# A change to a kernel

A Trainium2 kernel in raw Bass. Each change is traced through the code before it is run; then its result is given, and at the end why.

## The inputs

The reference program's inputs, by name, type and shape:

~~~text
L0_attn_x: float32 [2, 2048, 256]
L0_attn_w_attn: float32 [256, 768]
L0_attn_w_proj: float32 [256, 256]
L0_attn_lambda_q1: float32 [8]
L0_attn_lambda_q2: float32 [8]
L0_attn_lambda_k1: float32 [8]
L0_attn_lambda_k2: float32 [8]
L0_attn_gamma: float32 [16]
L0_ffn_gate_w: float32 [8, 256]
L0_ffn_beta: float32 [8]
L0_ffn_gate_proj_w: float32 [8, 256, 512]
L0_ffn_up_proj_w: float32 [8, 256, 512]
L0_ffn_down_proj_w: float32 [8, 512, 256]
L0_ffn_shared_gate_w: float32 [1, 256, 512]
L0_ffn_shared_up_w: float32 [1, 256, 512]
L0_ffn_shared_down_w: float32 [1, 512, 256]
L1_attn_in_proj_w: float32 [1024, 256]
L1_attn_conv_w: float32 [512, 1, 4]
L1_attn_conv_b: float32 [512]
L1_attn_x_proj_w: float32 [48, 512]
L1_attn_dt_proj_w: float32 [512, 16]
L1_attn_dt_proj_b: float32 [512]
L1_attn_A_log: float32 [512, 16]
L1_attn_D_skip: float32 [512]
L1_attn_out_proj_w: float32 [256, 512]
L1_ffn_k0: bool [512, 1024]
L1_ffn_k1: bool [1024, 1024]
L1_ffn_k2: bool [1024, 256]
L1_ffn_s0: float32 []
L1_ffn_s1: float32 []
L1_ffn_s2: float32 []
~~~

## The kernel

This version passes the check below. Parts that the changes do not touch are left out, as marked.

~~~python
import numpy as np
import concourse.bass as bass
from concourse import mybir
from contextlib import ExitStack
F32 = mybir.dt.float32
BF16 = mybir.dt.bfloat16
F16 = mybir.dt.float16
U32 = mybir.dt.uint32
U8 = mybir.dt.uint8
ACT = mybir.ActivationFunctionType
ALU = mybir.AluOpType
AX = mybir.AxisListType
P = 128
BATCH, T, D = 2, 2048, 256
N = BATCH * T
BLK = 512
NBLK = N // BLK
BPB = T // BLK
# ... lines 19 to 21 left out
HEADS, HD = 16, 8
VD = 2 * HD
# ... lines 24 to 26 left out
CREDIT = 1
LAMBDA_INIT = 0.2
NEG = -1e30
ST_T = T // P
NH = BATCH * HEADS
VW = 32
OC = VD + 1
DI = 512
CT = DI // P
NS = 16
# ... lines 37 to 43 left out
REG = N + P
RT = (2 * N + E * (P - 1)) // P + 1
# ... lines 46 to 48 left out
def credited(ctx, nc, sems, name):
    sems.append(ctx.enter_context(nc.semaphore(name)))
    return sems[-1]
class Chain:
    def __init__(self, eng, sem, per_turn=0):
        self.eng, self.sem, self.per, self.n, self.base = eng, sem, per_turn, 0, 0
    def turn(self, base):
        self.base, self.n = base, 0
    def mark(self, ins):
        ins.then_inc(self.sem, 1)
        self.n += 1
    def wait(self):
        self.eng.wait_ge(self.sem, self.base + self.n + CREDIT)
    def after(self, ins):
        self.mark(ins)
        self.wait()
    def end(self):
        assert self.n == self.per, (self.n, self.per)
def phase_norm_qkv(nc, io, keep, dram):
    with ExitStack() as ctx:
        sb = lambda name, shape, dt=F32: ctx.enter_context(nc.sbuf_tensor(name, shape, dt))
        ps = lambda name, shape, dt=F32: ctx.enter_context(nc.psum_tensor(name, shape, dt))
        sems = []
        sem = lambda name: credited(ctx, nc, sems, name)
# ... lines 73 to 88 left out
        before = sb("before", [P, P])
# ... lines 90 to 113 left out
        count = sb("count", [P, E])
# ... lines 115 to 144 left out
        scattered = ctx.enter_context(nc.semaphore("a_scattered"))
# ... lines 146 to 167 left out
        block = ctx.enter_context(nc.Block())
# ... lines 169 to 172 left out
        def _(sp):
            for s in sems:
# ... lines 175 to 178 left out
            sp.dma_start(beta[:], io["beta"].partition_broadcast(P)).then_inc(gate_in, 16)
# ... lines 180 to 183 left out
            def load(b):
                sp.wait_ge(xn_ready, b + CREDIT)
                sp.dma_start(x[:], x_blk[b]).then_inc(x_in, 16)
            def store(n, f):
# ... lines 188 to 190 left out
                rows = dram["q" if f < 2 else "k"]
# ... lines 192 to 208 left out
            for e in range(E):
                row = sp.value_load(tail[0:1, e:e + 1], min_val=e * REG, max_val=e * REG + N)
                sp.dma_start(dram["rows"][bass.ds(row, P), :], zeros[:]).then_inc(tail_out, 16)
# ... lines 212 to 218 left out
        def _(pool):
            c = Chain(pool, pchain)
            c.after(pool.memset(keep["ident"][:], 0.0))
            c.after(pool.affine_select(out=keep["ident"][:], in_=keep["ident"][:], compare_op=ALU.not_equal, fill=1.0,
                                       base=0, pattern=[[-1, P]], channel_multiplier=1))
            c.mark(pool.iota(iota_u[:, 0:E], pattern=[[1, E]], base=0, channel_multiplier=0))
            c.mark(pool.iota(iota_u[:, E:E + NT], pattern=[[P, NT]], base=0, channel_multiplier=0))
            c.mark(pool.iota(iota_u[:, E + NT:], pattern=[[1, RT]], base=0, channel_multiplier=0))
            c.wait()
            pool.tensor_copy(iota_f[:], iota_u[:]).then_inc(iota_ready, 1)
            c.mark(pool.memset(zeros[:], 0.0))
            c.mark(pool.memset(before[:], 1.0))
            c.after(pool.memset(ones[:], 1.0))
            pool.affine_select(out=before[:], in_=before[:], compare_op=ALU.is_gt, fill=0.0, base=0,
                               pattern=[[1, P]], channel_multiplier=-1).then_inc(consts, 1)
            for n in range(NBLK):
                pool.wait_ge(slot_ready, n + 1 + CREDIT)
                for k in range(2):
                    for j in range(TPB):
                        pool.indirect_dma_start(dram["rows"], bass.IndirectOffsetOnAxis(slot[n % 2][:, k, j:j + 1], 0),
                                                xn[n % 2][:, j, :], None).then_inc(scattered, 16)
                pool.wait_ge(scattered, 16 * 2 * TPB * (n + 1))
        @block.vector
        def _(dve):
            c = Chain(dve, dchain)
            def statistics(n):
# ... lines 245 to 247 left out
                c.wait()
# ... lines 249 to 251 left out
                c.wait()
                dve.tensor_scalar(rstd[:], mv[:, :, 1], EPS, None, ALU.add).then_inc(stats_ready, 1)
# ... lines 254 to 263 left out
            def choose(n):
# ... lines 265 to 270 left out
                c.wait()
# ... lines 272 to 274 left out
                c.wait()
# ... lines 276 to 280 left out
                c.wait()
# ... lines 282 to 300 left out
            def place_rows(n):
# ... lines 302 to 308 left out
                c.wait()
# ... lines 310 to 326 left out
            def tables():
# ... lines 328 to 332 left out
                c.wait()
# ... lines 334 to 346 left out
                c.wait()
# ... lines 348 to 355 left out
                c.wait()
# ... lines 357 to 388 left out
        def _(act):
# ... lines 390 to 457 left out
        def _(pe):
# ... lines 459 to 543 left out
def phase_experts(nc, io, keep, dram):
    with ExitStack() as ctx:
        sb = lambda name, shape, dt=F32: ctx.enter_context(nc.sbuf_tensor(name, shape, dt))
        ps = lambda name, shape, dt=F32: ctx.enter_context(nc.psum_tensor(name, shape, dt))
# ... lines 548 to 553 stand in the diff
        h = sb("h", [P, 2, M])
        hT = sb("hT", [P, 2, MT, P])
        y = sb("y", [P, 2, D])
# ... lines 557 to 563 left out
        xT_ready = sem("m_xT_ready")
        gu_done, sg_ready, h_ready = sem("m_gu_done"), sem("m_sg_ready"), sem("m_h_ready")
# ... lines 566 to 571 stand in the diff
            for i in range(first, lo):
                step(i, i % 2)
            with eng.Fori(0, (hi - lo) // 2) as j:
                for s in range(2):
                    step(2 * j + lo + s, s)
            for i in range(hi, last + 1):
                step(i, i % 2)
        def known(i, lo, hi=RT):
            return not isinstance(i, int) or lo <= i < hi
        def at(table, i):
            return table[:, i:i + 1] if isinstance(i, int) else table[:, bass.ds(i, 1)]
        def half(i, s):
# ... lines 584 to 590 stand in the diff
                if known(i, 2):
                    sp.wait_ge(x_turned, i - 1 + CREDIT)
                sp.dma_start(x[:, s], dram["rows"][bass.ds(row, P), :]).then_inc(x_in[s], 16)
            def store(i, s):
                sp.wait_ge(y_ready, i + 1 + CREDIT)
                rows = slice(N + i * P, N + (i + 1) * P) if isinstance(i, int) else bass.ds(i * P + N, P)
                sp.dma_start(dram["y"][rows, :], y[:, s]).then_inc(y_out[s], 16)
            def step(i, s):
                if known(i + 1, 0):
# ... lines 600 to 608 stand in the diff
                if known(i, 0):
                    act.wait_ge(gu_done, i + 1 + CREDIT)
                    if known(i, 2):
                        act.wait_ge(h_ready, i - 1 + CREDIT)
                    act.activation(sg[:, s], psG[:, s], ACT.Silu).then_inc(sg_ready, 1)
                if known(i - 1, 0):
                    act.wait_ge(h_turned, i + CREDIT)
                    if known(i - 1, 2):
                        act.wait_ge(d_done, i - 2 + CREDIT)
                    act.copy(hT[:, 1 - s].rearrange("p m t -> p (m t)"), psH[:, 1 - s].rearrange("p m t -> p (m t)"))\
                       .then_inc(hT_ready, 1)
            steps(act, step, 0, RT)
        @block.vector
        def _(dve):
            def step(i, s):
                if known(i + 1, 0):
                    dve.wait_ge(x_turned, i + 2 + CREDIT)
                    if known(i + 1, 2):
                        dve.wait_ge(gu_done, i + CREDIT)
                    dve.tensor_copy(xT[:, 1 - s], psX[:]).then_inc(xT_ready, 1)
                if known(i, 0):
                    dve.wait_ge(sg_ready, i + 1 + CREDIT)
                    if known(i, 2):
                        dve.wait_ge(h_turned, i - 1 + CREDIT)
                    dve.tensor_tensor(h[:, s], sg[:, s], psU[:, s], ALU.mult).then_inc(h_ready, 1)
                if known(i - 2, 0):
                    dve.wait_ge(d_done, i - 1 + CREDIT)
# ... lines 636 to 641 stand in the diff
            pe.wait_ge(keep["moe_w"], 16 * 3 * E)
            def turn_x(i, s):
                pe.wait_ge(x_in[s], 16 * half(i, s) + 16 + CREDIT)
                if known(i, 1):
                    pe.wait_ge(xT_ready, i + CREDIT)
                for k in range(KD):
                    ins = pe.transpose(psX[:, k], x[:, s, k * P:(k + 1) * P], keep["ident"][:])
                ins.then_inc(x_turned, 1)
            def step(i, s):
                if known(i, 0):
                    e = pe.value_load(at(keep["table"][0:1, 0], i), min_val=0, max_val=E - 1)
                    pe.wait_ge(xT_ready, i + 1 + CREDIT)
                    if known(i, 2):
                        pe.wait_ge(h_ready, i - 1 + CREDIT)
                    for w, dst in ((keep["wg"], psG), (keep["wu"], psU)):
                        for k in range(KD):
                            ins = pe.matmul(dst[:, s], xT[:, s, k], w[:, bass.ds(e, 1), k].rearrange("p o m -> p (o m)"),
                                            start=(k == 0), stop=(k == KD - 1))
                    ins.then_inc(gu_done, 1)
                if known(i + 1, 0):
                    turn_x(i + 1, 1 - s)
                if known(i - 2, 0):
                    e = pe.value_load(at(keep["table"][0:1, 0], i - 2), min_val=0, max_val=E - 1)
                    pe.wait_ge(hT_ready, i - 1 + CREDIT)
                    if known(i - 2, 1):
                        pe.wait_ge(y_ready, i - 2 + CREDIT)
                    for m in range(MT):
                        ins = pe.matmul(psY[:], hT[:, s, m], keep["wd"][:, bass.ds(e, 1), m].rearrange("p o d -> p (o d)"),
                                        start=(m == 0), stop=(m == MT - 1))
                    ins.then_inc(d_done, 1)
                if known(i - 1, 0):
                    pe.wait_ge(h_ready, i + CREDIT)
                    if known(i - 1, 2):
                        pe.wait_ge(hT_ready, i - 2 + CREDIT)
                    for m in range(MT):
                        ins = pe.transpose(psH[:, 1 - s, m], h[:, 1 - s, m * P:(m + 1) * P], keep["ident"][:])
                    ins.then_inc(h_turned, 1)
            steps(pe, step, -1, RT + 1)
# ... lines 680 to 693 left out
def later_loads(io, keep):
# ... lines 695 to 707 left out
    for i in range(2):
        for p in range(CT // 2):
            rows = slice(DI + p * 2 * P + i * P, DI + p * 2 * P + (i + 1) * P)
# ... lines 711 to 717 left out
    for n, name in enumerate(("conv_b", "dt_b", "D_skip")):
        for c in range(CT):
            got.append((keep["vec"][:, n, c:c + 1], io[name][c * P:(c + 1) * P].unsqueeze(1)))
    for n, name in enumerate(("s0", "s1", "s2")):
        got.append((keep["scal"][:, n:n + 1], io[name].partition_broadcast(P)))
    for g in range(P // VD):
        got.append((keep["gamma"][g * VD:(g + 1) * VD, :], io["gamma"].unsqueeze(1)))
    return got
def phase_attention(nc, io, keep, dram):
    with ExitStack() as ctx:
        sb = lambda name, shape, dt=F32: ctx.enter_context(nc.sbuf_tensor(name, shape, dt))
        ps = lambda name, shape, dt=F32: ctx.enter_context(nc.psum_tensor(name, shape, dt))
        sems = []
        sem = lambda name: credited(ctx, nc, sems, name)
        STEPS, ITEMS = score_steps(), max_items()
# ... lines 733 to 735 left out
        RING = 4
# ... lines 737 to 743 left out
        LAST = [max(k for k, s in enumerate(STEPS) if s[0] == c) for c in range(BPB)]
        DIAG = [k for k, (c, st, off, first) in enumerate(STEPS) if st >= TPB * c]
        MIX = 3
        GATHER, MIX_AT = TPB * 3 + 1, TPB * 6 + 1
        HALF = P // 2
# ... lines 749 to 756 stand in the diff
        nmax = sb("nmax", [P, 2 * ST_T])
# ... lines 758 to 766 stand in the diff
        rl = sb("rl", [P, ST_T])
        o1 = sb("o1", [P, ST_T, VD])
        o2 = sb("o2", [P, ST_T, VD])
        mix_x = [sb(f"mix_x{s}", [P, D]) for s in range(MIX)]
        mix_f = [sb(f"mix_f{s}", [P, D]) for s in range(MIX)]
# ... lines 772 to 793 stand in the diff
        prob_masked = sem("b_prob_masked")
        pv_done = sem("b_pv_done")
        ov_ready = sem("b_ov_ready")
        ring_full = sem("b_ring_full")
# ... lines 798 to 805 left out
        post_done = sem("b_post_done")
        mix_in = [sem(f"b_mix_in{s}") for s in range(MIX)]
# ... lines 808 to 813 stand in the diff
        v_rows = keep["v"][:].rearrange("p b h s d -> p (b h) s d")
        o_rows = keep["o"]
        def place_items():
            spans = [2 * (BLK - off) + 110 for c, st, off, first in STEPS]
            costs = [sum(w for i, ch, w in parts) + 100 for a, parts, masked in ITEMS]
            late, early, done = [[] for _ in STEPS], [[] for _ in STEPS], 0
            for x, cost in enumerate(costs):
# ... lines 821 to 825 left out
                (late if at >= 0 else early)[k].append(x)
            return late, early
# ... lines 828 to 832 left out
        def fills_at(g):
# ... lines 834 to 841 left out
            for m in (n - 1, n):
                for c in range(BPB):
                    if 0 <= m < NH and NSTEP * m + LAST[c] + FOLD == g:
                        got.append(("fold", m, c))
            return got
        FILLS = [fills_at(g) for g in range(END)]
        PLACE = {fill: at for at, fill in enumerate(START + [x for fills in FILLS for x in fills])}
        def freed(eng, fill):
            at = PLACE[fill]
# ... lines 851 to 856 left out
                    if 0 <= m < NH and NSTEP * m + LAST[c] + lag == g]
        @block.sync
# ... lines 859 to 867 stand in the diff
                    sp.wait_ge(scores_done, NSTEP * (n - RING + 1) + CREDIT)
                for a in range(2):
                    row, lo = 2 * n + a, HALF * a
                    sp.dma_start(qslab[u][lo:lo + 3 * HD, :], q_rows[row, 0].unsqueeze(0).to_broadcast([3, HD, T]))\
                      .then_inc(slab_in[u], 16)
                    sp.dma_start(qslab[u][lo + 3 * HD:lo + 5 * HD, :], q_rows[row, 1].unsqueeze(0).to_broadcast([2, HD, T]))\
                      .then_inc(slab_in[u], 16)
                    sp.dma_start(qslab[u][lo + 5 * HD:lo + 6 * HD, :], q_rows[row, 2]).then_inc(slab_in[u], 16)
                    for at, count in ((0, 3), (3, 2), (5, 1)):
                        sp.dma_start(kslab[u][lo + at * HD:lo + (at + count) * HD, :],
                                     k_rows[row, 0:count].rearrange("x d t -> (x d) t")).then_inc(slab_in[u], 16)
            def maxima(n):
                sp.wait_ge(mpart_ready, n + 1 + CREDIT)
                for a in range(2):
                    for x in range(3):
                        row = HALF * a + KM + x
                        sp.dma_start(qslab[n % RING][row:row + 1, :].rearrange("o (i t) -> o i t", t=P),
                                     mpart[a * ST_T:(a + 1) * ST_T, x, :]).then_inc(mrow_in, 16)
            tile_rows = lambda t, n: t[n * P:(n + 1) * P, :]
            def mix_load(n):
# ... lines 888 to 890 left out
                sp.dma_start(mix_f[n % MIX][:], tile_rows(dram["y"], n)).then_inc(mix_in[n % MIX], 16)
            def mix_store(n):
                sp.wait_ge(mix_step, 4 * (n + 1) + CREDIT)
                sp.dma_start(tile_rows(dram["xf"], n), mix_x[n % MIX][:]).then_inc(mix_out, 16)
                sp.wait_ge(mix_out, 16 * n + 16 + CREDIT)
            later = later_loads(io, keep)
# ... lines 897 to 904 stand in the diff
            for n in range(2, NH):
                load(n)
# ... lines 907 to 913 left out
            for n in range(NH - 3, NH):
                mix_store(n)
# ... lines 916 to 940 stand in the diff
                    pool.wait_ge(pv_done, NSTEP * (n - 1) + CREDIT)
                pool.tensor_copy(vaug[n % 2][:, :, 0:VD], v_rows[:, n]).then_inc(v_ready, 1)
# ... lines 943 to 954 left out
            def mask(n, k):
# ... lines 956 to 959 left out
                pool.affine_select(out=region, in_=region, compare_op=ALU.is_ge, fill=0.0, base=BLK * c + off - P * st,
                                   pattern=[[0, 2], [1, w]], channel_multiplier=-1).then_inc(prob_masked, 1)
            def combine(n):
                pool.wait_ge(rs_ready, n + 1 + CREDIT)
                pool.wait_ge(post_done, n + CREDIT)
                pool.tensor_tensor(o1[:], o[:, n % 2, :, 0, 0:VD], rs[:, :, 0:1].to_broadcast([P, ST_T, VD]), ALU.mult)\
                    .then_inc(pchain, 1)
                pool.tensor_tensor(o2[:], o[:, n % 2, :, 1, 0:VD], rl[:].unsqueeze(2).to_broadcast([P, ST_T, VD]),
                                   ALU.mult).then_inc(pchain, 1)
                pool.wait_ge(pchain, 2 * n + 2 + CREDIT)
                pool.tensor_tensor(o_rows[:, n], o1[:], o2[:], ALU.subtract).then_inc(post_done, 1)
            def gather(n):
                if n >= 2:
                    pool.wait_ge(mix_step, 4 * (n - 1) + CREDIT)
                for x in range(2):
                    at = x * TPB + n % TPB
                    pool.indirect_dma_start(routed[n % 2][:, x, :], None, dram["y"],
                                            bass.IndirectOffsetOnAxis(keep["yslot"][:, n // TPB, at:at + 1], 0))\
                        .then_inc(gathered[n % 2], 16)
            def mix(n, step):
                x, f, g = mix_x[n % MIX], mix_f[n % MIX], routed[n % 2]
                if step == 0:
                    pool.wait_ge(mix_in[n % MIX], 32 * (n // MIX + 1) + CREDIT)
                    pool.wait_ge(mix_step, 4 * n + CREDIT)
                    pool.tensor_tensor(mix_s[:], x[:], f[:], ALU.add).then_inc(mix_step, 1)
                elif step == 1:
                    pool.wait_ge(gathered[n % 2], 32 * (n // 2 + 1))
                    c = keep["c"][:, n // TPB].rearrange("p (x j) -> p x j", x=2)[:, :, n % TPB:n % TPB + 1]
                    pool.tensor_tensor(mix_w[:], g[:], c.to_broadcast([P, 2, D]), ALU.mult).then_inc(mix_step, 1)
                elif step == 2:
                    pool.wait_ge(mix_step, 4 * n + 2 + CREDIT)
                    pool.tensor_tensor(mix_s[:], mix_s[:], mix_w[:, 0], ALU.add).then_inc(mix_step, 1)
                else:
                    pool.wait_ge(mix_step, 4 * n + 3 + CREDIT)
                    pool.tensor_tensor(x[:], mix_s[:], mix_w[:, 1], ALU.add).then_inc(mix_step, 1)
# ... lines 995 to 997 left out
            for g in range(END):
# ... lines 999 to 1009 left out
                for m, c in sums_at(g, POST):
                    if c == BPB - 1:
# ... lines 1012 to 1019 stand in the diff
                if g >= BUFS:
                    act.wait_ge(pv_done, g - BUFS + 1 + CREDIT)
                act.activation(prob[g % BUFS][:, :, off:BLK], psS[g % 2][:, :, off:BLK], ACT.Exp).then_inc(prob_ready, 1)
            def copy_sum(n, c):
                act.wait_ge(pv_done, NSTEP * n + LAST[c] + 1 + CREDIT)
                act.copy(ov[c % 2][:], psV[:]).then_inc(ov_ready, 1)
            def copy_fold(n, c):
                at = PLACE[("fold", n, c)]
                act.wait_ge(ring_full, at + 1 + CREDIT)
                if n >= 2:
                    act.wait_ge(post_done, n - 1 + CREDIT)
                act.copy(o[:, n % 2, TPB * c:TPB * c + TPB].rearrange("p i a d -> p (i a d)"),
                         psR[at % BANKS][:, 0:TPB * 2 * OC]).then_inc(ring_free[at % BANKS], 1)
            def copy_max(n):
                at = PLACE[("turn", n, 0)]
                act.wait_ge(ring_full, at + 1 + CREDIT)
                act.wait_ge(mpart_ready, n + CREDIT)
                act.copy(mT[:], psR[at % BANKS][0:2 * ST_T, 0:P]).then_inc(ring_free[at % BANKS], 1)
            copy_max(0)
            for g in range(END):
                if g < TOTAL:
                    exponentials(g)
                for kind, n, c in FILLS[g]:
                    if kind == "fold":
                        copy_fold(n, c)
                    if kind == "turn":
                        copy_max(n)
                for n, c in sums_at(g, LAG):
                    copy_sum(n, c)
# ... lines 1049 to 1061 stand in the diff
                if u == 0:
# ... lines 1063 to 1069 stand in the diff
                count, lo = len(parts), BPB * i + ch
                at = PLACE[("max", n, x)]
                if x == 0 and n:
                    dve.wait_ge(nmax_ready, n + CREDIT)
                dve.wait_ge(ring_full, at + 1 + CREDIT)
                dve.tensor_reduce(pmax[:, a].rearrange("p i c -> p (i c)")[:, lo:lo + (count - 1) * NEXT + 1:NEXT],
                                  psR[at % BANKS][:, 0:count * w].rearrange("p (n w) -> p n w", w=w), AX.X, ALU.max)\
                   .then_inc(ring_free[at % BANKS], 1)
            def whole_max(n):
# ... lines 1079 to 1082 left out
                dve.tensor_reduce(nmax[:], pmax[:].rearrange("p a i c -> p (a i) c"), AX.X, ALU.max, negate=True)\
                   .then_inc(nmax_ready, 1)
            def weights(n):
                freed(dve, ("fold", n, BPB - 1))
# ... lines 1087 to 1089 left out
                dve.tensor_scalar(rl[:], rs[:, :, 1], lam[:, 1:2], None, ALU.mult).then_inc(rs_ready, 1)
# ... lines 1091 to 1097 left out
            for g in range(END):
                fills(FILLS[g])
                for n, c in sums_at(g, POST):
                    if c == BPB - 1:
# ... lines 1102 to 1108 stand in the diff
                    pe.wait_ge(ring_free[at % BANKS], at // BANKS + CREDIT)
                return psR[at % BANKS]
            def max_products(n, x):
                a, parts, masked = ITEMS[x]
                u, rows = n % RING, slice(HALF * a, HALF * a + KM)
                dst = take(("max", n, x))
                if x == 0:
                    pe.wait_ge(slab_in[u], 192 * (n // RING + 1) + CREDIT)
                for m, (i, ch, w) in enumerate(parts):
                    ins = pe.matmul(dst[:, m * w:(m + 1) * w], qslab[u][rows, i * P:(i + 1) * P],
                                    kslab[u][rows, ch * BLK:ch * BLK + w], start=(m == 0), stop=True,
# ... lines 1120 to 1122 left out
            def max_mask(n, x):
# ... lines 1124 to 1128 left out
                rows = slice(HALF * a, HALF * a + HALF)
                for part in range(2):
                    ins = pe.matmul(dst[:, :, w - P:w], ident_b[rows, part],
                                    mask_q[rows, part].unsqueeze(1).to_broadcast([HALF, len(parts), P]),
                                    start=False, stop=(part == 1), skip_group_check=True)
# ... lines 1134 to 1138 left out
            def fold_sum(n, c):
                pe.wait_ge(ov_ready, BPB * n + c + 1 + CREDIT)
                dst = take(("fold", n, c))
                for i in range(TPB):
                    ins = pe.matmul(dst[:, i * 2 * OC:(i + 1) * 2 * OC], ov[c % 2][:, i * P:(i + 1) * P],
# ... lines 1144 to 1154 left out
            def scores(g, order):
# ... lines 1156 to 1162 left out
                for a in order:
                    rows = slice(HALF * a, HALF * a + KS)
# ... lines 1165 to 1167 left out
            def value_products(g):
# ... lines 1169 to 1176 left out
                for a in range(2):
                    lo = (2 * a + st % 2) * VW
# ... lines 1179 to 1196 left out
def phase_project(nc, io, keep, dram):
    with ExitStack() as ctx:
        sb = lambda name, shape, dt=F32: ctx.enter_context(nc.sbuf_tensor(name, shape, dt))
        ps = lambda name, shape, dt=F32: ctx.enter_context(nc.psum_tensor(name, shape, dt))
        sems = []
        sem = lambda name: credited(ctx, nc, sems, name)
# ... lines 1203 to 1258 left out
        block = ctx.enter_context(nc.Block())
# ... lines 1260 to 1275 left out
        rows = lambda t, n: t[n * BLK:(n + 1) * BLK, :].rearrange("(j p) d -> p j d", p=P)
        @block.sync
        def _(sp):
            for s in sems + [keep["x_in"], keep["x1_in"]]:
                sp.sem_inc(s, CREDIT)
            def load(n):
                if n >= XF:
                    sp.wait_ge(x1_ready, n - XF + 1 + CREDIT)
                sp.dma_start(xf[n % XF][:], rows(dram["xf"], n)).then_inc(xf_in[n % XF], 16)
            for n in range(XF):
                load(n)
            for n in range(NBLK):
                sp.wait_ge(x1_ready, n + 1 + CREDIT)
                sp.dma_start(rows(dram["x1"], n), x1[n % 2][:]).then_inc(x1_out[n % 2], 16)
                if n + XF < NBLK:
                    load(n + XF)
                if n == 1:
                    sp.wait_ge(x1_out[0], 16 + CREDIT)
                    sp.dma_start(keep["x1"][:], rows(dram["x1"], 0)).then_inc(keep["x1_in"], 16)
                if n == 2:
                    sp.wait_ge(xnT_out[0], 16 + CREDIT)
                    sp.dma_start(keep["xT"][:], dram["xn2T"][:, :, 0:BLK].rearrange("k p t -> p k t"))\
                      .then_inc(keep["x_in"], 16)
            for s in range(2):
                sp.wait_ge(x1_out[s], 16 * (NBLK // 2) + CREDIT)
                sp.wait_ge(xnT_out[s], 16 * (NBLK // 2) + CREDIT)
        @block.gpsimd
        def _(pool):
            for n in range(NBLK):
                pool.wait_ge(ss_ready, n + CREDIT)
                ob = heads_of(n)
                pool.tensor_tensor(sq[:], ob, ob, ALU.mult).then_inc(sq_ready, 1)
        @block.scalar
        def _(act):
# ... lines 1310 to 1341 left out
            act.activation(a_exp[:], keep["a_log"][:], ACT.Exp).then_inc(a_exp_ready, 1)
            for x in range(4):
                copy_weight(x)
            for c in range(CT):
                for half in range(2):
                    rows = slice(P // 2 * half, P // 2 * (half + 1))
# ... lines 1348 to 1366 left out
        def _(dve):
            def head_squares(n):
                dve.wait_ge(sq_ready, n + 1 + CREDIT)
                dve.tensor_reduce(ss[:], sq[:], AX.X, ALU.add).then_inc(ss_ready, 1)
                dve.wait_ge(ss_ready, n + 1 + CREDIT)
                dve.tensor_scalar(var[:], ss[:], 1.0 / VD, EPS, ALU.mult, ALU.add).then_inc(var_ready, 1)
# ... lines 1373 to 1384 left out
            def residual(n):
# ... lines 1386 to 1390 left out
                dve.tensor_tensor(x1[n % 2][:], psO[n % 2][:], xf[n % XF][:], ALU.add).then_inc(x1_ready, 1)
# ... lines 1392 to 1402 left out
                dve.tensor_scalar(vare[:], mv[:, :, 1], EPS, None, ALU.add).then_inc(vare_ready, 1)
# ... lines 1404 to 1414 left out
            dve.tensor_scalar(wps[:], wp[:], gamma[:, 0:1], 1.0 - LAMBDA_INIT, ALU.mult, ALU.mult).then_inc(w_ready, 1)
# ... lines 1416 to 1422 left out
            dve.tensor_tensor(fac[:, 1:2], fac[:, 0:1], scal[:, 2:3], ALU.mult).then_inc(fac_ready, 1)
# ... lines 1424 to 1430 left out
            dve.tensor_scalar(keep["w0"][:], kd[:], sgn[:, 0:1], None, ALU.mult).then_inc(wchain, 1)
# ... lines 1432 to 1439 left out
        def _(pe):
            def turn_weight(x):
# ... lines 1442 to 1444 left out
                for m, raw in enumerate(parts):
                    rows = raw.shape[0]
# ... lines 1447 to 1486 left out
def phase_state_space(nc, io, keep, dram, out):
    with ExitStack() as ctx:
        sb = lambda name, shape, dt=F32: ctx.enter_context(nc.sbuf_tensor(name, shape, dt))
        ps = lambda name, shape, dt=F32: ctx.enter_context(nc.psum_tensor(name, shape, dt))
        sems = []
        sem = lambda name: credited(ctx, nc, sems, name)
# ... lines 1493 to 1495 left out
        SEG = NS * PAIR
# ... lines 1497 to 1502 left out
        HALF = P // 2
# ... lines 1504 to 1563 left out
        block = ctx.enter_context(nc.Block())
# ... lines 1565 to 1602 left out
        def places():
            got, count, until = {}, [0, 0], [0, 0]
# ... lines 1605 to 1620 left out
        def unit(g):
            blk, t = g // UNITS, g % UNITS
            pair, step = t // SEG, t % SEG
# ... lines 1624 to 1633 left out
        def _(sp):
            for s in sems:
# ... lines 1636 to 1664 left out
            for k in range(SPREADS):
                blk, step = k // (2 * NS), k % (2 * NS)
# ... lines 1667 to 1685 left out
        def _(pool):
# ... lines 1687 to 1689 left out
            for part in range(3):
                rows = slice(part * 2 * NS, (part + 1) * 2 * NS)
                ins = pool.affine_select(out=pick[rows], in_=pick[rows], compare_op=ALU.is_equal, fill=0.0, base=0,
                                         pattern=[[-1, 2 * NS]], channel_multiplier=1)
                c.after(ins) if part < 2 else c.mark(ins)
            def step_size(nb, c):
                pool.wait_ge(ln_ready, 2 * nb + c // PAIR + 1 + CREDIT)
                pool.tensor_tensor(dt_[:, c], dt_[:, c], cv[:, c % PAIR], ALU.add).then_inc(dt_ready, 1)
            def low_part(nb, kind, f):
# ... lines 1699 to 1702 left out
                hi, lo = (f1h, f1l) if kind == "l1" else (f2h, f2l)
                pool.tensor_tensor(lo[:, f], relu[:, x % 2], hi[:, f], ALU.subtract).then_inc(low_ready, 1)
# ... lines 1705 to 1707 left out
            def rest(nb, part):
                pool.wait_ge(xchain, 4 * nb + 2 * part + 1 + CREDIT)
# ... lines 1710 to 1713 left out
            def scaled_input(nb, c):
# ... lines 1715 to 1718 left out
                pool.tensor_tensor(dtx[:, c], dt_[:, c], xs[:, input_tile(nb, c)], ALU.mult).then_inc(dtx_ready, 1)
# ... lines 1720 to 1725 left out
            for g in range(ALL):
# ... lines 1727 to 1732 left out
                pool.tensor_tensor(hc[:, g % CR], h[:, g % HR], crep[:, g // PAIR % SPR], ALU.mult).then_inc(hc_ready, 1)
# ... lines 1734 to 1751 left out
        def _(act):
# ... lines 1753 to 1818 left out
            def log_exp(nb, pair):
                act.wait_ge(ab_ready, CT * nb + PAIR * (pair + 1) + CREDIT)
                act.activation(cv[:], cv[:], ACT.Exp, scale=-1.0).then_inc(ex_ready, 1)
# ... lines 1822 to 1835 left out
            def decay(g):
# ... lines 1837 to 1840 left out
                act.activation(a[:, g % AR], dt_[:, c], ACT.Exp, scale=a_neg[:, c, s:s + 1]).then_inc(a_ready, 1)
# ... lines 1842 to 1900 left out
        def _(dve):
# ... lines 1902 to 1909 left out
            def input_term(g):
# ... lines 1911 to 1916 left out
                dve.tensor_tensor(psU[g % 2][:], dtx[:, c], psX[g // PAIR % 2][:], ALU.mult).then_inc(u_ready, 1)
            def scan(g):
# ... lines 1919 to 1925 left out
                dve.tensor_tensor_scan(h[:, g % HR], a[:, g % AR], psU[g % 2][:],
                                       0.0 if blk % BPB == 0 else state[:, c, s:s + 1],
                                       ALU.mult, ALU.add).then_inc(h_ready, 1)
            def gate(nb, pair):
                dve.wait_ge(y_added, NS * (2 * nb + pair + 1) + CREDIT)
                dve.wait_ge(sz_ready, nb + 1 + CREDIT)
                for j in range(PAIR):
                    c = PAIR * pair + j
                    dve.tensor_tensor(sz[:, nb % 2, c], psY[j][:], sz[:, nb % 2, c], ALU.mult).then_inc(ys_ready, 1)
            def sign_out(nb, f):
# ... lines 1936 to 1939 left out
                dve.scalar_tensor_tensor(out=r[:, 2 * f:2 * f + 2].rearrange("p j d -> p (j d)"),
                                         in0=psW[s][:], scalar=fac[:, 1:2],
                                         in1=x1[:, 2 * f:2 * f + 2].rearrange("p j d -> p (j d)"),
                                         op0=ALU.mult, op1=ALU.add).then_inc(free[s], 1)
            def add_out(nb, j):
# ... lines 1945 to 1947 left out
                dve.tensor_tensor(r[:, 2 * j:2 * j + 2].rearrange("p j d -> p (j d)"), psW[s][:],
                                  r[:, 2 * j:2 * j + 2].rearrange("p j d -> p (j d)"), ALU.add).then_inc(free[s], 1)
# ... lines 1950 to 1978 left out
        def _(pe):
# ... lines 1980 to 2055 left out
            def add_states(k):
                blk, t, c, s = unit(PAIR * k)
                if s == 0:
                    pe.wait_ge(ys_ready, PAIR * (k // NS) + CREDIT)
                    for m in range(PAIR):
                        for half in range(2):
                            rows = slice(HALF * half, HALF * half + HALF)
# ... lines 2063 to 2065 left out
                for m in range(PAIR):
                    for half in range(2):
                        rows = slice(HALF * half, HALF * half + HALF)
# ... lines 2069 to 2075 left out
            for g in range(ALL):
# ... lines 2077 to 2080 left out
                for kind, e, lo, hi in PLAN[blk][t]:
                    if kind in ("xz", "cv", "xd", "dt"):
                        input_products(block_of(blk, kind, e), kind, e, lo, hi)
                    elif kind == "out":
                        out_products(blk - 1, e, lo, hi)
                    else:
                        sign_products(blk, kind, e, lo, hi)
# ... lines 2088 to 2093 left out
def build(nc, io, out):
    with ExitStack() as ctx:
        scratch = lambda name, shape, dt=F32: nc.dram_tensor(name, shape, dt, kind="Internal").ap()
        dram = {
            "rows": scratch("rows_d", [E * REG, D]),
            "y": scratch("y_d", [TT * P, D]),
            "q": scratch("q_d", [BATCH, 2 * HEADS, 3, HD, T], BF16),
            "k": scratch("k_d", [BATCH, 2 * HEADS, 3, HD, T], BF16),
# ... lines 2102 to 2106 left out
        sb = lambda c, name, shape, dt=F32: c.enter_context(nc.sbuf_tensor(name, shape, dt))
        far = lambda name, shape, dt=F32: ctx.enter_context(nc.sbuf_tensor(name, shape, dt, side="right"))
        keep = {
# ... lines 2110 to 2116 left out
            "later_in": ctx.enter_context(nc.semaphore("later_in")),
            "x_in": ctx.enter_context(nc.semaphore("d_x_in")),
# ... lines 2119 to 2124 stand in the diff
            keep["v"] = sb(attn, "v_all", [P, BATCH, HEADS, ST_T, VD])
            with ExitStack() as moe:
                keep["hot"] = sb(moe, "hot_all", [P, NBLK, 2, TPB, E])
                keep["slot"] = sb(moe, "slot_all", [P, NBLK, 2 * TPB])
                keep["table"] = sb(moe, "table", [P, 2, RT], I32)
                keep["wg"] = sb(moe, "wg", [P, NE, KD, M])
# ... lines 2131 to 2136 stand in the diff
            keep["raw_out"] = sb(attn, "raw_out", [P, KD, DI])
            keep["raw_x"] = sb(attn, "raw_x", [XD, DI])
            keep["raw_dt"] = sb(attn, "raw_dt", [P, CT, RANK])
            keep["k0"] = sb(attn, "k0", [P, 2 * KD, F1], U8)
            keep["k1"] = sb(attn, "k1", [P, FT, F1], U8)
            keep["k2"] = sb(attn, "k2", [P, FT, D], U8)
# ... lines 2143 to 2148 stand in the diff
            keep["wdtT"] = far("wdtT", [RANK, DI])
            keep["w0"] = far("w0", [P, KD, F1], F16)
# ... lines 2151 to 2156 left out
            phase_project(nc, io, keep, dram)
        phase_state_space(nc, io, keep, dram, out)
_SHORT = {
    "L0_attn_x": "x", "L0_attn_w_attn": "w_attn", "L0_attn_w_proj": "w_proj", "L0_attn_lambda_q1": "lq1",
    "L0_attn_lambda_q2": "lq2", "L0_attn_lambda_k1": "lk1", "L0_attn_lambda_k2": "lk2", "L0_attn_gamma": "gamma",
# ... lines 2162 to 2168 left out
def kernel(**inputs):
# ... lines 2170 to 2174 left out
    arrays, io = {}, {}
    for name, short in _SHORT.items():
# ... lines 2177 to 2180 left out
        io[short] = nc.dram_tensor(f"in_{name}_dram", a.shape, _mybir.dt.from_np(a.dtype), kind="ExternalInput").ap()
    io["x"] = io["x"].rearrange("b t d -> (b t) d")
    out = nc.dram_tensor("out_0_dram", (BATCH, T, D), _mybir.dt.float32, kind="ExternalOutput").ap()
# ... lines 2184 to 2186 left out
~~~

## The check

Each version is built for the chip and then run in the instruction-level simulator with its race detector on. The run must end, and the outputs must be finite and agree with the reference within bounds. A version can fail by a data race, a semaphore race, a deadlock, NaN or inf, wrong values, a read of memory that it has not written, or a refusal by the build. The simulator fills memory that was never written with NaN and refuses most reads of bytes that still belong to an earlier tile. The race detector takes semaphore waits and drains, with what follows from them, as order. Queue order serves between TensorE's matmuls and transposes, except in the row-tile case below; on another engine it does not order a compute instruction's write after an earlier compute instruction's read, whatever the distance. It also counts as data races, when nothing orders them, two engines on one PSUM bank and 32-partition quadrant, reads included; two matmuls from different row tiles of one tiling mode into one bank and quadrant; and two Pool instructions in which different Q7 cores both read or both write the same 16 partitions, the cores being counted from each operand's start partition. A wait on an engine's compute instruction covers its earlier compute instructions. Most reads of SBUF or PSUM bytes last written under another tensor's name are refused, padding included.

## Change 1, to the kernel above

~~~diff
--- before.py
+++ after.py
@@ -548,6 +548,11 @@
         sems = []
         sem = lambda name: credited(ctx, nc, sems, name)
         MT = M // P
+        HALF = P // 2
+        SLABS = 2
+        kslabs, qslabs = keep["kslabs"], keep["qslabs"]
+        ident_b, mask_q, fold, lam_in, lam_s = (keep[x] for x in ("ident_b", "mask_q", "fold", "lam_in", "lam_s"))
+        lam_w = sb("lam_w", [P, 2, HD])
         x = sb("x_e", [P, 2, D])
         xT = sb("xT_e", [P, 2, KD, P])
         sg = sb("sg", [P, 2, M])
@@ -566,6 +571,10 @@
         h_turned, hT_ready = sem("m_h_turned"), sem("m_hT_ready")
         d_done, y_ready = sem("m_d_done"), sem("m_y_ready")
         y_out = [sem(f"m_y_out{s}") for s in range(2)]
+        early_made = sem("m_early_made")
+        lam_load = sem("m_lam_load")
+        lam_step = sem("m_lam_step")
+        slab_in = keep["early_in"]
         block = ctx.enter_context(nc.Block())
         def steps(eng, step, first, last):
             lo, hi = 4, RT - 2
@@ -584,7 +593,7 @@
             return (i - s) // 2
         @block.sync
         def _(sp):
-            for s in sems:
+            for s in sems + slab_in:
                 sp.sem_inc(s, CREDIT)
             def load(i, s):
                 row = sp.value_load(at(keep["table"][0:1, 1], i), min_val=0, max_val=E * REG - P)
@@ -600,9 +609,48 @@
                     load(i + 1, 1 - s)
                 if known(i - 4, 0):
                     store(i - 4, s)
-            steps(sp, step, -1, RT + 3)
+            load(0, 0)
+            for w, name in enumerate(("lq1", "lk1", "lq2", "lk2")):
+                sp.dma_start(lam_in[:, w, :], io[name].partition_broadcast(P)).then_inc(lam_load, 16)
+            q_rows = dram["q"].rearrange("b n x d t -> (b n) x d t")
+            k_rows = dram["k"].rearrange("b n x d t -> (b n) x d t")
+            sp.wait_ge(early_made, 2 * SLABS + CREDIT)
+            for n in range(SLABS):
+                for a in range(2):
+                    row, lo = 2 * n + a, HALF * a
+                    for at_, count, part in ((0, 3, 0), (3, 2, 1), (5, 1, 2)):
+                        sp.dma_start(qslabs[n][lo + at_ * HD:lo + (at_ + count) * HD, :],
+                                     q_rows[row, part].unsqueeze(0).to_broadcast([count, HD, T])).then_inc(slab_in[n], 16)
+                    for at_, count in ((0, 3), (3, 2), (5, 1)):
+                        sp.dma_start(kslabs[n][lo + at_ * HD:lo + (at_ + count) * HD, :],
+                                     k_rows[row, 0:count].rearrange("x d t -> (x d) t")).then_inc(slab_in[n], 16)
+            steps(sp, step, 0, RT + 3)
             for s in range(2):
                 sp.wait_ge(y_out[s], 16 * (RT // 2) + CREDIT)
+            for n in range(SLABS):
+                sp.wait_ge(slab_in[n], 192 + CREDIT)
+        @block.gpsimd
+        def _(pool):
+            c = Chain(pool, early_made)
+            c.wait()
+            for n in range(SLABS):
+                for a in range(2):
+                    c.mark(pool.memset(kslabs[n][HALF * a + 32:HALF * a + HALF, :], 1.0))
+            c.wait()
+            c.after(pool.memset(ident_b[:], 0.0))
+            c.after(pool.memset(mask_q[:], 0.0))
+            c.after(pool.memset(fold[:], 0.0))
+            for a in range(2):
+                rows = slice(HALF * a, HALF * a + HALF)
+                for part in range(2):
+                    c.mark(pool.affine_select(out=ident_b[rows, part], in_=ident_b[rows, part], compare_op=ALU.not_equal,
+                                              fill=1.0, base=HALF * part, pattern=[[-1, P]], channel_multiplier=1))
+                    c.mark(pool.affine_select(out=mask_q[rows, part], in_=mask_q[rows, part], compare_op=ALU.is_ge,
+                                              fill=NEG, base=HALF * part, pattern=[[-1, P]], channel_multiplier=1))
+            c.wait()
+            for odd in range(2):
+                c.after(pool.affine_select(out=fold[:], in_=fold[:], compare_op=ALU.not_equal, fill=1.0,
+                                           base=-VW * odd, pattern=[[-2 * VW, 2], [-1, OC]], channel_multiplier=1))
         @block.scalar
         def _(act):
             def step(i, s):
@@ -636,6 +684,11 @@
                     if known(i - 2, 2):
                         dve.wait_ge(y_out[s], 16 * half(i - 2, s) + CREDIT)
                     dve.tensor_copy(y[:, s], psY[:]).then_inc(y_ready, 1)
+            lc = Chain(dve, lam_step)
+            dve.wait_ge(lam_load, 64 + CREDIT)
+            lv = lam_in[:].rearrange("p (m w) d -> p m w d", w=2)
+            lc.after(dve.tensor_tensor(lam_w[:], lv[:, :, 0], lv[:, :, 1], ALU.mult))
+            lc.after(dve.tensor_reduce(lam_s[:], lam_w[:], AX.X, ALU.add))
             steps(dve, step, -1, RT + 1)
         @block.tensor
         def _(pe):
@@ -749,8 +802,10 @@
         KM = 6 * HD
         KS = KM + 3
         NEXT = TPB * BPB + 1
-        kslab = [sb(f"kslab{u}", [P, T], BF16) for u in range(RING)]
-        qslab = [sb(f"qslab{u}", [P, T], BF16) for u in range(RING)]
+        SLABS = 2
+        ident_b, mask_q, fold, lam_s = (keep[x] for x in ("ident_b", "mask_q", "fold", "lam_s"))
+        kslab = keep["kslabs"] + [sb(f"kslab{u}", [P, T], BF16) for u in range(SLABS, RING)]
+        qslab = keep["qslabs"] + [sb(f"qslab{u}", [P, T], BF16) for u in range(SLABS, RING)]
         vaug = [sb(f"vaug{u}", [P, ST_T, VW]) for u in range(2)]
         prob = [sb(f"prob{s}", [P, 2, BLK]) for s in range(BUFS)]
         pmax = sb("pmax", [P, 2, ST_T, BPB])
@@ -758,9 +813,6 @@
         mT = sb("mT", [2 * ST_T, P])
         mrest = sb("mrest", [2 * ST_T, 2, P])
         mpart = sb("mpart", [2 * ST_T, 3, P], BF16)
-        ident_b = sb("ident_b", [P, 2, P], BF16)
-        mask_q = sb("mask_q", [P, 2, P], BF16)
-        fold = sb("fold", [P, 2, OC])
         ov = [sb(f"ov{s}", [P, BLK]) for s in range(2)]
         o = sb("o_head", [P, 2, ST_T, 2, OC])
         rs = sb("rs", [P, ST_T, 2])
@@ -772,22 +824,15 @@
         routed = [sb(f"routed{s}", [P, 2, D]) for s in range(2)]
         mix_w = sb("mix_w", [P, 2, D])
         mix_s = sb("mix_s", [P, D])
-        lam_in = sb("lam_in", [P, 4, HD])
-        lam_w = sb("lam_w", [P, 2, HD])
-        lam_s = sb("lam_s", [P, 2])
         lam_e = sb("lam_e", [P, 2])
         lam = sb("lam", [P, 2])
         psS = [ps(f"psS{s}", [P, 2, BLK]) for s in range(2)]
         psR = [ps(f"psR{s}", [P, BLK]) for s in range(BANKS)]
         psV = ps("psVo", [P, BLK])
-        lam_load = sem("b_lam_load")
         lam_step = sem("b_lam_step")
-        lam_exp = sem("b_lam_exp")
-        lam_ready = sem("b_lam_ready")
         masks = sem("b_masks")
-        ones_ready = sem("b_ones_ready")
         setup = sem("b_setup")
-        slab_in = [sem(f"b_slab_in{u}") for u in range(RING)]
+        slab_in = keep["early_in"] + [sem(f"b_slab_in{u}") for u in range(SLABS, RING)]
         mrow_in = sem("b_mrow_in")
         scores_done = sem("b_scores_done")
         prob_ready = sem("b_prob_ready")
@@ -808,6 +853,7 @@
         gathered = [ctx.enter_context(nc.semaphore(f"b_gathered{s}")) for s in range(2)]
         mix_step = sem("b_mix_step")
         mix_out = sem("b_mix_out")
+        started = sem("b_started")
         block = ctx.enter_context(nc.Block())
         q_rows = dram["q"].rearrange("b n x d t -> (b n) x d t")
         k_rows = dram["k"].rearrange("b n x d t -> (b n) x d t")
@@ -859,9 +905,7 @@
         def _(sp):
             for s in sems:
                 sp.sem_inc(s, CREDIT)
-            for w, name in enumerate(("lq1", "lk1", "lq2", "lk2")):
-                sp.dma_start(lam_in[:, w, :], io[name].partition_broadcast(P)).then_inc(lam_load, 16)
-            sp.wait_ge(ones_ready, 2 * RING + CREDIT)
+            sp.wait_ge(masks, 2 * (RING - SLABS) + CREDIT)
             def load(n):
                 u = n % RING
                 if n >= RING:
@@ -897,8 +941,6 @@
             def load_weights(n):
                 for dst, src in later[2 * n:2 * n + 2]:
                     sp.dma_start(dst, src).then_inc(keep["later_in"], 16)
-            load(0)
-            load(1)
             maxima(0)
             mix_load(0)
             mix_load(1)
@@ -916,25 +958,11 @@
         @block.gpsimd
         def _(pool):
             c = Chain(pool, masks)
-            for u in range(RING):
+            pool.wait_ge(started, CREDIT)
+            for u in range(SLABS, RING):
                 for a in range(2):
-                    pool.memset(kslab[u][HALF * a + 32:HALF * a + HALF, :], 1.0).then_inc(ones_ready, 1)
-            pool.wait_ge(ones_ready, 2 * RING + CREDIT)
-            c.mark(pool.memset(ident_b[:], 0.0))
-            c.mark(pool.memset(mask_q[:], 0.0))
-            c.mark(pool.memset(fold[:], 0.0))
+                    c.mark(pool.memset(kslab[u][HALF * a + 32:HALF * a + HALF, :], 1.0))
             c.wait()
-            for a in range(2):
-                rows = slice(HALF * a, HALF * a + HALF)
-                for part in range(2):
-                    c.mark(pool.affine_select(out=ident_b[rows, part], in_=ident_b[rows, part], compare_op=ALU.not_equal,
-                                              fill=1.0, base=HALF * part, pattern=[[-1, P]], channel_multiplier=1))
-                    c.mark(pool.affine_select(out=mask_q[rows, part], in_=mask_q[rows, part], compare_op=ALU.is_ge,
-                                              fill=NEG, base=HALF * part, pattern=[[-1, P]], channel_multiplier=1))
-            c.wait()
-            for odd in range(2):
-                c.after(pool.affine_select(out=fold[:], in_=fold[:], compare_op=ALU.not_equal, fill=1.0,
-                                           base=-VW * odd, pattern=[[-2 * VW, 2], [-1, OC]], channel_multiplier=1))
             pool.wait_ge(setup, 1 + CREDIT)
             def values(n):
                 if n >= 2:
@@ -1012,8 +1040,8 @@
                         combine(m)
         @block.scalar
         def _(act):
-            act.wait_ge(lam_step, 2 + CREDIT)
-            act.activation(lam_e[:], lam_s[:], ACT.Exp).then_inc(lam_exp, 1)
+            act.wait_ge(started, CREDIT)
+            act.activation(lam_e[:], lam_s[:], ACT.Exp).then_inc(lam_step, 1)
             def exponentials(g):
                 off = STEPS[g % NSTEP][2]
                 act.wait_ge(scores_done, g + 1 + CREDIT)
@@ -1049,13 +1077,10 @@
         @block.vector
         def _(dve):
             lc = Chain(dve, lam_step)
-            dve.wait_ge(lam_load, 64 + CREDIT)
-            lv = lam_in[:].rearrange("p (m w) d -> p m w d", w=2)
-            lc.after(dve.tensor_tensor(lam_w[:], lv[:, :, 0], lv[:, :, 1], ALU.mult))
-            lc.after(dve.tensor_reduce(lam_s[:], lam_w[:], AX.X, ALU.add))
-            dve.wait_ge(lam_exp, 1 + CREDIT)
+            dve.wait_ge(lam_step, 1 + CREDIT)
+            lc.n += 1
             lc.after(dve.tensor_tensor(lam[:, 0:1], lam_e[:, 0:1], lam_e[:, 1:2], ALU.subtract))
-            dve.tensor_scalar(lam[:, 1:2], lam[:, 0:1], LAMBDA_INIT, None, ALU.add).then_inc(lam_ready, 1)
+            lc.after(dve.tensor_scalar(lam[:, 1:2], lam[:, 0:1], LAMBDA_INIT, None, ALU.add))
             for u in range(2):
                 lc.mark(dve.memset(vaug[u][:, :, VD + 1:VW], 0.0))
                 ins = dve.memset(vaug[u][:, :, VD:VD + 1], 1.0)
@@ -1063,7 +1088,6 @@
                     lc.mark(ins)
             ins.then_inc(setup, 1)
             lc.after(dve.memset(pmax[:], NEG))
-            dve.wait_ge(lam_ready, 1 + CREDIT)
             def take_max(n, x):
                 a, parts, masked = ITEMS[x]
                 i, ch, w = parts[0]
@@ -1102,7 +1126,7 @@
                         weights(n)
         @block.tensor
         def _(pe):
-            pe.wait_ge(masks, 13 + CREDIT)
+            pe.wait_ge(started, CREDIT)
             def take(fill):
                 at = PLACE[fill]
                 if at >= BANKS:
@@ -2119,6 +2143,7 @@
             "x1_in": ctx.enter_context(nc.semaphore("d_x1_in")),
             "moe_w": ctx.enter_context(nc.semaphore("moe_w")),
         }
+        early = ExitStack()
         with ExitStack() as attn:
             keep["c"] = sb(attn, "c_all", [P, NBLK, 2 * TPB])
             keep["yslot"] = sb(attn, "yslot_all", [P, NBLK, 2 * TPB], I32)
@@ -2131,6 +2156,15 @@
                 keep["wu"] = sb(moe, "wu", [P, NE, KD, M])
                 keep["wd"] = sb(moe, "wd", [P, NE, M // P, D])
                 phase_norm_qkv(nc, io, keep, dram)
+                side = lambda name, shape, dt: early.enter_context(nc.sbuf_tensor(name, shape, dt, side="right"))
+                keep["kslabs"] = [side(f"kslab{u}", [P, T], BF16) for u in range(2)]
+                keep["qslabs"] = [side(f"qslab{u}", [P, T], BF16) for u in range(2)]
+                keep["ident_b"] = side("ident_b", [P, 2, P], BF16)
+                keep["mask_q"] = side("mask_q", [P, 2, P], BF16)
+                keep["fold"] = side("fold", [P, 2, OC], F32)
+                keep["lam_in"] = side("lam_in", [P, 4, HD], F32)
+                keep["lam_s"] = side("lam_s", [P, 2], F32)
+                keep["early_in"] = [early.enter_context(nc.semaphore(f"b_slab_in{u}")) for u in range(2)]
                 phase_experts(nc, io, keep, dram)
             keep["o"] = sb(attn, "o_all", [P, NH, ST_T, VD])
             keep["raw_in"] = sb(attn, "raw_in", [P, ET, D])
@@ -2143,6 +2177,7 @@
             keep["wp"] = sb(attn, "wp", [P, KD, D])
             keep["gamma"] = sb(attn, "gamma", [P, 1])
             phase_attention(nc, io, keep, dram)
+            early.close()
             keep["winT"] = far("winT", [P, KD, 2 * DI])
             keep["woutT"] = far("woutT", [P, CT, D])
             keep["wxT"] = far("wxT", [P, CT, XD])
~~~

### Trace

1. Hunks in order.
   - Experts head: `SLABS`, aliases of `keep` buffers, `lam_w` (64 B per partition).
   - New semaphores `early_made`, `lam_load`, `lam_step`; `slab_in = keep["early_in"]`.
   - SP credits `sems + slab_in`.
   - SP calls `load(0, 0)`, loads `lam_in`, loads slabs 0 and 1, steps from 0, and waits at the end. A new Pool program builds ones, `ident_b`, `mask_q` and `fold`.
   - Experts DVE computes `lam_w` and `lam_s`.
   - Attention: slabs 0 and 1, the masks, `lam_s` and `early_in` come from `keep`; four semaphores go, `started` comes.
   - Attention SP waits on `masks` and drops `load(0)`, `load(1)`; Pool makes ones for slabs 2 and 3 only; ACT, DVE and PE starts are rewritten.
   - Build: `early` stack with right-side tensors and two semaphores, closed after attention.

2. SP in experts. The old `steps(sp, step, -1, RT + 3)` began with i = -1, s = 1, which did only `load(0, 0)` (the store of -5 is not known). The new explicit call followed by `steps(sp, step, 0, RT + 3)` covers i = 0..3, the Fori, then the tail. The load sequence is the same. Does a loop variable hide the helper `at`? The new loops use `at_`, so `at(keep["table"]...)` still resolves.

3. Pool counts in experts. `c.wait()` with n = 0 waits for 1, the credit. Four memsets bring `early_made` to 5, and Pool waits for 5. Three `after` calls reach 8; eight selects reach 16; Pool waits 16; two folds reach 17 and 18, each waited. SP waits `2 * SLABS + CREDIT` = 5. Could a later increment stand in for a memset? The fifth Pool increment is issued only after Pool has itself seen 5, so 5 means the credit and all four memsets.

4. Q7 cores. The memsets start at partitions 32 and 96 and cover 32 rows: core 0 has 32-47 or 96-111, core 1 the rest, the same for both slabs. The full-height memsets start at 0 and put core 2 on 32-47, but a wait at 5 lies between. The selects start at 0 and 64 with 64 rows: core 0 takes 0-15 and 64-79, whereas the memsets had core 4 on 64-79. `c.after` on `fold` separates them, and `c.wait()` separates the selects from the full-height fold selects. The Trainium skill warns that consecutive Pool instructions are no barrier between Q7 cores; each change of partition-to-core mapping here has a semaphore wait.

5. Slab loads. Per slab and per a there are three q and three k DMAs: 12 × 16 = 192, plus credit 193. SP's final wait is `192 + CREDIT`. In attention PE waits `192 * (n // RING + 1) + CREDIT`: 193 for n = 0 and 1, 385 for n = 4 on u = 0. The early semaphores are credited once, in experts, and are absent from attention's `sems`, so 193 and 385 stay right. Rows lo+0..47 of k overwrite part of the ones in 32..47; the wait on 5 orders that, and rows 48..50 keep 1.0. The third q transfer uses `to_broadcast([1, HD, T])` into 8 rows, the same 3-D-into-2-D form as count 3.

6. Source of those loads: are `dram["q"]` and `dram["k"]` complete when experts begins? Their stores belong to the norm phase, and its final waits are left out. The norm phase's local store semaphores are not among the names used by the printed attention code, so the ordering that the passing version needs likely sits at or before the end of norm. Experts follows norm directly, so the earlier read gets the same order.

7. Does data made in experts reach attention's PE, which now waits only `started`? SP in experts waits `early_made` only for 5, not 18, so it does not itself cover `ident_b`, `mask_q` and `fold`. The order must come from the end of the Block. Evidence: the old attention Pool opened with `pool.memset(kslab[u]...)` and no wait at all, and Pool had no program in experts. Those slabs were allocated in left-side space after the `moe` tensors were released. Without a barrier at the Block's end that memset could have run beside the experts' use of that space. The barrier is thus implied by a passing program, and Pool reaches it after the wait for 18.

8. Lambda. Four loads give `lam_load` 64 + 1, and DVE waits exactly 65. The product is waited at `lam_step` 2 and the reduction at 3. SP issues the loads before its Pool wait, and Pool waits only for credits, so no cycle forms. In attention ACT passes `started`, reads `lam_s` under its one name and makes the new `lam_step` 2. DVE waits 2, before any DVE increment; `lc.n += 1`, then subtract waits 3 and the add waits 4. The vaug marks make 5, 6, 7 with the last memset on `setup`; pmax makes 8 and waits 8. `started` is the last credited semaphore, so ACT's increment follows the credit of `lam_step`. The dropped `lam_ready` wait is replaced by `lc.after` on the add.

9. Attention slabs 2 and 3. Four marks plus credit make `masks` 5; Pool and SP wait 5 before `load(2)`. PE's old `masks` 13 wait also ordered the ones. Is rows 48..50 of `kslab[2]` still ordered? Memset, SP wait on 5, DMA, `slab_in`, PE: the chain holds. `maxima(0)` writes rows 48..50 of qslab 0, disjoint from the loaded rows. Slabs 0 and 1 need no reload before n = 4 and 5, and those loads wait on `scores_done`.

10. Memory and stacks. The right side gains 4 × 4096 + 512 + 512 + 264 + 128 + 8 = 17808 bytes per partition in experts; attention loses the same tensors on the left, so its sum hardly moves. M, E and NE are left out, so the experts total cannot be formed exactly. `early` is closed before `far("winT")`, so the right stack unwinds in order, and no later code printed reads those names. `lam_w`, the slabs and the `b_slab_in` names are each declared once.

11. Weighing. No certain fault was found. The riskiest new access is PE reading `ident_b` and `mask_q` written by Pool in the preceding Block; the Pool wait after the final `c.after` and the Block boundary argued in step 7 close it. The residual risks are space in experts and that boundary. The forecast is a pass.

Verdict before the run: it passes the check (chance of passing: 80 in 100).

### Result

The version passed the check. It also gave the right result on a Trainium2 chip.

## Why change 1 passed

A near version failed with a semaphore race:

~~~text
SemaphoreRace: DVE (I-11492) waits for semaphore $169 b_ring_full >= 2, which can be met by PE (I-16324) (incremented it to 1), PE (I-16325) (incremented it to 2) and also by PE (I-16324) (incremented it to 1), SP (I-3901) (incremented it to 4): on hardware the wait may pass after either.
~~~

From that version to this one:

~~~diff
--- before.py
+++ after.py
@@ -854,4 +854,5 @@
         mix_step = sem("b_mix_step")
         mix_out = sem("b_mix_out")
+        started = sem("b_started")
         block = ctx.enter_context(nc.Block())
         q_rows = dram["q"].rearrange("b n x d t -> (b n) x d t")
@@ -958,5 +959,5 @@
         def _(pool):
             c = Chain(pool, masks)
-            c.wait()
+            pool.wait_ge(started, CREDIT)
             for u in range(SLABS, RING):
                 for a in range(2):
@@ -1040,5 +1041,5 @@
         @block.scalar
         def _(act):
-            act.wait_ge(lam_step, CREDIT)
+            act.wait_ge(started, CREDIT)
             act.activation(lam_e[:], lam_s[:], ACT.Exp).then_inc(lam_step, 1)
             def exponentials(g):
@@ -1126,4 +1127,5 @@
         @block.tensor
         def _(pe):
+            pe.wait_ge(started, CREDIT)
             def take(fill):
                 at = PLACE[fill]
~~~

The weak spot is PE's first product. PE used to be held by `pe.wait_ge(masks, 13 + CREDIT)`, then in `max_products` by `slab_in` at 193, whose DMAs SP issued after `for s in sems: sp.sem_inc(s, CREDIT)`. Those DMAs, and the credit of `early_in`, now lie in the experts phase, so 193 is met on entry. The first `take` calls also skip `ring_free`, since `if at >= BANKS` fails.

The near version had no start wait on PE. PE could raise `b_ring_full` before SP credited it. The message shows this: DVE's wait for 2, `at + 1 + CREDIT` at `at` = 0, can be met by two PE increments or by PE's first plus SP's credit, which in the simulated order arrived late and made 4.

In this version `started` is the last name passed to `sem`, so it is credited last, and a wait on it covers SP's earlier credits. `pe.wait_ge(started, CREDIT)` therefore puts every PE increment after the credit of `b_ring_full`. ACT waits `started` itself, and DVE follows through `lam_step` at 2.

The deciding rule, from the message, is that an increment which a wait did not count, and which could stand in for one that it counted, must be ordered after that wait or after the increments that it counted.

The trace in hindsight. The forecast was right. Step 10 has a false number: `fold` is `[P, 2, OC]` in F32 with `OC = VD + 1` = 17, so it takes 136 bytes per partition and not 264, and the sum is 17680 and not 17808; its conclusion does not change. Step 8's "Pool waits only for credits" is also too strong, since by step 3 Pool waits for its own increments as well; there is still no cycle. Step 8 came nearest with "`started` is the last credited semaphore", but applied it only to ACT and `lam_step`. Step 5 found 193 and the credit moved to experts, yet missed that this wait no longer holds PE back. Step 7 treated PE's `started` only as a question of data, and step 11 ranked `ident_b` and `mask_q` as riskiest, so the `b_ring_full` risk was never closed. Step 6 rested on left-out norm waits and step 7 inferred the Block barrier; step 10 left the experts space open. The pass settles these for the check, and the right result on a chip agrees. These counts recompute: 18 on `early_made` with the credit included, 193 and 385.

To carry over. When loads move to an earlier phase, check whether the wait on them also kept an engine behind the semaphore credits of the later phase; if so, and if a wait on a semaphore that this engine raises can be met by its increments in place of the credit, those increments need an order after that credit, for example by a wait on the last credit before its first increment.
